# A change to a kernel

A Trainium2 kernel in raw Bass. Each change is traced through the code before it is run; then its result is given, and at the end why.

## The inputs

From the reference program:

~~~python
kernel_name = 'mk_decoder_postln_d2_seqx_r4_19e76b'
~~~

The reference program's inputs, by name, type and shape:

~~~text
x: float32 [4, 512, 512]
fside_BxS2xS2_0: float32 [4, 512, 512]
ctx_1024: float32 [4, 512, 256]
L0_attn_in_proj_w: float32 [2048, 512]
L0_attn_conv_w: float32 [1024, 4]
L0_attn_conv_b: float32 [1024]
L0_attn_x_proj_w: float32 [160, 1024]
L0_attn_dt_proj_w: float32 [1024, 128]
L0_attn_dt_proj_b: float32 [1024]
L0_attn_A_log: float32 [1024, 16]
L0_attn_D: float32 [1024]
L0_attn_out_proj_w: float32 [512, 1024]
L0_ffn_w_gate: float32 [2048, 512]
L0_ffn_w_up: float32 [2048, 512]
L0_ffn_w_down: float32 [512, 2048]
L1_attn_mu_x: float32 [512]
L1_attn_Wx1: float32 [512, 160]
L1_attn_Wx2: float32 [5, 32, 512]
L1_attn_Wr: float32 [512, 256]
L1_attn_Ww1: float32 [512, 64]
L1_attn_Ww2: float32 [64, 256]
L1_attn_bw: float32 [256]
L1_attn_Wk: float32 [512, 256]
L1_attn_Wv: float32 [512, 512]
L1_attn_Wg: float32 [512, 512]
L1_attn_bonus: float32 [32, 8]
L1_attn_gn_w: float32 [16]
L1_attn_gn_b: float32 [16]
L1_attn_Wo: float32 [512, 512]
L1_xattn_in_proj_w: float32 [512, 256]
L1_xattn_conv_w: float32 [512, 1, 4]
L1_xattn_conv_b: float32 [512]
L1_xattn_x_proj_w: float32 [48, 512]
L1_xattn_dt_proj_w: float32 [512, 16]
L1_xattn_dt_proj_b: float32 [512]
L1_xattn_A_log: float32 [512, 16]
L1_xattn_D: float32 [512]
L1_ffn_Wr: float32 [512, 8]
L1_ffn_Wg: float32 [8, 512, 352]
L1_ffn_Wu: float32 [8, 512, 352]
L1_ffn_Wd: float32 [8, 352, 512]
L1_ffn_Sg: float32 [512, 1408]
L1_ffn_Su: float32 [512, 1408]
L1_ffn_Sd: float32 [1408, 512]
L1_ffn_Wsg: float32 [512, 1]
~~~

## The kernel

This version passes the check below. Parts that the changes do not touch are left out, as marked.

~~~python
from contextlib import ExitStack, contextmanager
from itertools import zip_longest
import concourse.bass as bass
from concourse import mybir
F32 = mybir.dt.float32
BF16 = mybir.dt.bfloat16
ALU = mybir.AluOpType
ACT = mybir.ActivationFunctionType
AX = mybir.AxisListType
P = 128
T = 512
HT = T // 2
KM = 4
# ... lines 14 to 23 left out
J0, KI0, TR0 = 8, 4, 128
J1, KI1, TR1 = 4, 2, 16
FFN_TILES = 16
NEXP, FEXP = 8, 352
# ... lines 28 to 48 left out
W_FFN = 0
W_MIX = W_FFN + hidden_slots(FFN_TILES)
W_PROJ = W_MIX + 8
W_WO = W_PROJ + 6
# ... lines 53 to 55 left out
NSLOTS = W_PREP1 + 5
def hidden_columns(tiles):
    columns = [2 * KM * P] * tiles + [0] * (hidden_slots(tiles) - tiles)
    for p in range(down_pieces(tiles)):
# ... lines 60 to 66 stand in the diff
for _name, _n in (("cw0", 4 * J0), ("cb0", J0), ("dtb0", J0), ("d0", J0), ("alog0", NST * J0),
                  ("cw1", 4 * J1), ("cb1", J1), ("dtb1", J1), ("d1", J1), ("alog1", NST * J1),
                  ("mu", KM), ("bw", 2), ("bonus", 2), ("gnw", KM), ("gnb", KM),
# ... lines 70 to 95 left out
class WeightStream:
# ... lines 97 to 99 left out
        self.at = {slot: n for n, slot in enumerate(order)}
# ... lines 101 to 103 left out
        if slot in self.at:
# ... lines 105 to 114 left out
    def wait(self, pe, slot):
        n = self.number(slot)
        pe.wait_ge(self.landed[n % RING], 16 * (n // RING + 1))
        return self.ring[:, n % RING, :, :]
    def done(self, slots=1):
        self.owed += slots
    def tell(self, product):
        if self.owed:
            product.then_inc(self.used, self.owed)
            self.owed = 0
class WeightSplitter:
    SEMAPHORES = [f"landed{i}" for i in range(SPLIT_RING)] + [f"stored{i}" for i in range(SPLIT_RING)] + ["high", "low_dve", "low_pool", "low_act", "rest"]
    def __init__(self, source, split, whole, parts, slots, pool_share, banks=None):
        self.source, self.split, self.whole, self.parts, self.slots = source, split, whole, parts, slots
# ... lines 129 to 131 left out
    def begin(self, sems):
        self.landed, self.stored = sems[0:SPLIT_RING], sems[SPLIT_RING:2 * SPLIT_RING]
        self.high_done, self.low_dve, self.low_pool, self.low_act, self.rest = sems[2 * SPLIT_RING:]
# ... lines 135 to 145 left out
    def rest_part(self, pe, n, ident, minus):
        before = sum(self.by_pe(i) for i in range(n))
# ... lines 148 to 150 left out
        for c in range(-(-self.columns[n] // T)):
            at = slice(c * T, min((c + 1) * T, self.columns[n]))
            bank = self.banks[:, c, 0:at.stop - at.start]
# ... lines 154 to 158 left out
        at = slice(0, self.columns[n])
        act.activation(self.parts[n % SPLIT_RING][:, 1, at], self.banks.rearrange("p c t -> p (c t)")[:, at], ACT.Copy).then_inc(self.low_act, 1)
    def move(self, sp, between=None):
# ... lines 162 to 181 left out
        at = slice(0, self.columns[n])
# ... lines 183 to 185 left out
        at = slice(0, self.columns[n])
# ... lines 187 to 190 left out
def high(x):
    flat = x.bitcast(BF16)
    if len(x.shape) == 3:
        return flat.rearrange("p k (t two) -> p k t two", two=2)[:, :, :, 1]
    return flat.rearrange("p (t two) -> p t two", two=2)[:, :, 1]
def low(engine, out, x):
    return engine.tensor_tensor(out, x, high(x), ALU.subtract)
def halves(region):
    return region.bitcast(BF16)
def product(k, pe, out, w, at, m, x_hi, x_lo, start, stop, rows=P, tell=False):
    rows = rows if isinstance(rows, slice) else slice(0, rows)
    w_hi, w_lo = w[rows, 0, at:at + m], w[rows, 1, at:at + m]
    mm = pe.matmul(out, w_hi, x_hi, start=start, stop=False)
    if tell:
        k.w.tell(mm)
    pe.matmul(out, w_hi, x_lo, start=False, stop=False)
    return pe.matmul(out, w_lo, x_hi, start=False, stop=stop)
def keep_busy(k, pe, bank, count):
    for _ in range(count):
        pe.matmul(k.ps[:, bank, :], k.identb, k.identb[:, None, :].broadcast_to([P, 4, P]), start=True, stop=True)
def stream_block(k, sp, slots_end, last=NSLOTS):
    k.w.load_until(sp, slots_end, RING - 1, last)
class ScanInputs:
    def __init__(self, k, which, source, banks, slots, dt_banks=None, row_banks=None, ready=False):
        self.ready = ready
        self.k, self.which, self.source, self.banks, self.slots = k, which, source, banks, slots
# ... lines 217 to 230 left out
    def bank(self, n):
        return self.k.ps[:, self.banks[n % 2], :]
# ... lines 233 to 240 left out
    def first_tap(self, act, j):
        if j >= 3:
            act.wait_ge(self.xs, j - 2)
        act.activation(self.v(j), self.source(j), ACT.Identity, bias=self.cb[:, j:j + 1],
                       scale=self.cw[:, 4 * j + 3:4 * j + 4]).then_inc(self.tap, 1)
# ... lines 246 to 264 left out
        act.activation(self.row(r), self.row_bank(r), ACT.Copy, scale=16.0).then_inc(self.row_in, 1)
# ... lines 266 to 307 left out
        for out, at, m, done in ((self.bank(0)[0:self.TR, :], n * width, self.TR, self.ts_mm),
                                 (self.bank(1), n * width + self.TR, P, self.bcs_mm)):
# ... lines 310 to 316 left out
        wt = self.weights(pe, "dt")
        at = 0 if self.which == 0 else 2 * KM * P
# ... lines 319 to 341 left out
        at = P * (r // GRP)
# ... lines 343 to 348 left out
        xsplit, proj, copied = [k.sem(f"start_{n}") for n in ("xsplit", "proj", "copied")]
        s = ScanInputs(k, 0, lambda j: k.projected[:, j, :], (4, 5), {"low": W_PREP0, "dt": W_PREP0 + 1})
        blk = ctx.enter_context(nc.Block())
        @blk.sync
        def _(sp):
            k.w.load_until(sp, slot, RING, last)
            def more_weights(n):
                if n in (2, 4):
                    k.w.load_until(sp, slot, RING + n // 2, last)
            splitter.move(sp, more_weights)
# ... lines 359 to 400 left out
        def _(pool):
            s.build_spread(pool)
            for n in range(early):
                splitter.low_part(pool, n)
            for j in range(J0):
                s.split_x(pool, j)
            for n in range(early, count):
                splitter.low_part(pool, n)
# ... lines 409 to 421 left out
def second_preparation(nc, k, slot, last, sources, store=None):
    with ExitStack() as ctx:
        def sem(name):
            return k.sem(f"second_{name}")
        xsplit, proj, copied, gproj, gated, gsplit, mgate, msplit = [
            sem(n) for n in ("xsplit", "proj", "copied", "gproj", "gated", "gsplit", "mgate", "msplit")]
        ctx_in, res_in, weights_in, stored = [sem(n) for n in ("ctx_in", "res_in", "weights_in", "stored")]
# ... lines 429 to 439 left out
        blk = ctx.enter_context(nc.Block())
# ... lines 441 to 582 left out
            def gate(j):
                if here:
                    dve.wait_ge(gated, j + 1)
                dve.tensor_tensor(k.y0[:, j, :], k.y0[:, j, :], gates_in[:, j, :], ALU.mult).then_inc(mgate, 1)
# ... lines 587 to 617 left out
def hidden_and_scan(nc, k, tag, tiles, slot, which, gated, last, splitter=None, early=()):
    J = None if which is None else (J0, J1)[which]
# ... lines 620 to 623 left out
    NB = len(k.states)
# ... lines 625 to 627 left out
        def sem(name):
            return k.sem(f"{tag}_{name}")
# ... lines 630 to 638 left out
        hidlo, xsplit, down, taken = [sem(n) for n in ("hidlo", "xsplit", "down", "taken")]
        dt_mm, dtx_mm, decay, others = [sem(n) for n in ("dt_mm", "dtx_mm", "decay", "others")]
# ... lines 641 to 643 left out
        inp, scanned, read, reduced, yout = [sem(n) for n in ("inp", "scanned", "read", "reduced", "yout")]
        blk = ctx.enter_context(nc.Block())
# ... lines 646 to 675 left out
        def _(sp):
            stream_block(k, sp, slot + (hidden_slots(tiles) if tiles else 0), last)
            if splitter:
                splitter.move(sp)
# ... lines 680 to 918 left out
        def _(pool):
            for s in range(blocks):
                pool.wait_ge(scanned, s + 1)
                pool.tensor_tensor(quartet(s), quartet(s), k.out_rows, ALU.mult).then_inc(read, 1)
# ... lines 923 to 971 left out
        xc = self.k.xc
# ... lines 973 to 984 left out
def layer_norm(nc, k, tag, parts, slots_end, last, store=None, load=None, ranges=(), residual=None):
    with ExitStack() as ctx:
        stored, loaded, ranged = [k.sem(f"{tag}_{n}") for n in ("stored", "loaded", "ranged")]
        norm = LayerNorm(k, tag, parts, k.xr if residual is None else residual, [k.ps[:, 4 + h, 0:HT] for h in range(2)],
                         [k.ps[:, 6 + h, 0:HT] for h in range(2)])
        blk = ctx.enter_context(nc.Block())
# ... lines 991 to 1002 left out
        def _(pe):
            norm.means(pe)
            norm.variances(pe)
            keep_busy(k, pe, 0, 20)
        @blk.scalar
        def _(act):
            norm.squares(act)
            norm.factors(act)
        @blk.vector
        def _(dve):
            norm.sums(dve)
            norm.centred(dve)
            for dst, src in ranges:
                dve.tensor_reduce(dst, src, AX.X, ALU.max, apply_absolute_value=True).then_inc(ranged, 1)
            norm.scaled(dve)
# ... lines 1018 to 1021 left out
        blk = ctx.enter_context(nc.Block())
        @blk.sync
        def _(sp):
            stream_block(k, sp, slots_end, last)
# ... lines 1026 to 1049 left out
        def _(pool):
            s.build_spread(pool)
# ... lines 1052 to 1064 left out
def quant_linear(nc, k, tag, kt, xt, wt, w_range, hidden, slots_end, last):
    with ExitStack() as ctx:
        def sem(name):
            return k.sem(f"{tag}_{name}")
# ... lines 1069 to 1073 left out
        blk = ctx.enter_context(nc.Block())
# ... lines 1075 to 1082 left out
        H = R[:, 12800:14848].rearrange("p (c t) -> p c t", t=T)
        A = k.xc[:, :, :]
# ... lines 1085 to 1088 left out
        def _(sp):
            stream_block(k, sp, slots_end, last)
        @blk.vector
        def _(dve):
# ... lines 1093 to 1117 left out
            for p in range(4):
                rows = slice(2 * p, 2 * p + 2)
# ... lines 1120 to 1127 left out
            for oc in range(4):
                dve.wait_ge(mm_done, oc + 1)
                dst = H[:, oc, :] if hidden else A[:, oc, :]
# ... lines 1131 to 1137 left out
        def _(act):
            act.activation(k.warm, k.eps, ACT.Sqrt).then_inc(warm, 1)
# ... lines 1140 to 1142 left out
            for c in range(kt):
                act.activation(ws[:, c, :], wt[:, c, :], ACT.Copy, scale=col(4)[:, c:c + 1]).then_inc(smooth_w, 1)
            act.wait_ge(sc, 1)
            for c in range(8):
                act.activation(q1[:, c, :], k.ps[:, c, 0:n], ACT.Identity, bias=k.magic[:, 0:1],
                               scale=col(8, 8)[:, c:c + 1]).then_inc(rounded, 1)
            for s in range(2):
                for f in range(0, kt, 1 + s):
                    act.wait_ge(back, s * kt + f + 1)
                    act.activation(qT[:, s, f, :], psb[:, 4 * s + f, 0:T], ACT.Copy).then_inc(copied, 1)
            act.wait_ge(scale_bc, 1)
            act.activation(k.row[:], k.ps[:, 4, :], ACT.Copy).then_inc(bc_copied, 1)
            if hidden:
                act.preload_act_table(ACT.Silu)
                act.wait_ge(out, 2)
                act.activation(A[:, 0:2, :], H[:, 0:2, :], ACT.Silu).then_inc(hsilu, 1)
        @blk.tensor
        def _(pe):
# ... lines 1161 to 1189 left out
            for oc in range(4):
                for f in range(kt):
                    mm = pe.matmul(k.ps[:, oc, :], qT[:, 1, f, oc * P:(oc + 1) * P], qT[:, 0, f, :], start=(f == 0), stop=(f == kt - 1))
# ... lines 1193 to 1351 stand in the diff
                                        k.rr[:, g % 2, None, :].broadcast_to([P, b - a, T]), ALU.mult)
        def share(g):
# ... lines 1354 to 1438 stand in the diff
                    mm = pe.matmul(k.ps[:, 4 + i, :], sel, high(k.vv[row, m, :]), start=True, stop=False)
                    if i == 0:
                        k.w.tell(mm)
                    mm = pe.matmul(k.ps[:, 4 + i, :], sel, k.vv_lo[row, m, :], start=False, stop=True)
                mm.then_inc(vb, 1)
            def reduce(g):
                m, q = divmod(g, 2)
                pe.wait_ge(prod, g + 1)
                if m == 1:
                    pe.wait_ge(bv, KM)
                if m >= 2:
                    pe.wait_ge(osum, m - 1)
                for i in range(4):
                    if i == share(g):
                        pe.wait_ge(own_prod, g + 1)
# ... lines 1454 to 1483 stand in the diff
            return k.sem(f"close_{name}")
        mean, cent, sq, var, ln, rs, gat, nrm, out, gsplit, scaled = [
            sem(n) for n in ("mean", "cent", "sq", "var", "ln", "rs", "gat", "nrm", "out", "gsplit", "scaled")]
        mixed, turned, zg, yz = [sem(n) for n in ("mixed", "turned", "zg", "yz")]
# ... lines 1488 to 1494 left out
        blk = ctx.enter_context(nc.Block())
        o = k.oo
        S = k.xc[:, 0, :]
# ... lines 1498 to 1501 left out
        def first_rows(engine, step):
            for g in range(4):
                engine.dma_start(k.da[step][32 * g:32 * g + 32, 0, 1:T], k.dt0[32 * step:32 * step + 32, 0, 1:T]).then_inc(first_in[step], 16)
        @blk.sync
        def _(sp):
            stream_block(k, sp, W_MOE, last)
            if ahead:
                sp.wait_ge(s.dtsum, 1)
                for step in range(2):
                    first_rows(sp, step)
                sp.wait_ge(first_in[1], 64)
        @blk.tensor
        def _(pe):
            def mix(c):
                wt = k.w.wait(pe, W_WO + c // 2)
                pe.wait_ge(gsplit, c + 1)
# ... lines 1518 to 1522 left out
                if c == KM - 1:
                    mm.then_inc(mixed, 1)
# ... lines 1525 to 1580 left out
        def _(act):
            def share(c):
                act.activation(k.offset[:, c, :], k.gg[:, c, :], ACT.Copy, scale=k.gnb[:, c:c + 1])
                act.activation(k.gg[:, c, :], k.gg[:, c, :], ACT.Copy, scale=k.gnw[:, c:c + 1]).then_inc(scaled, 1)
# ... lines 1585 to 1663 left out
        def _(dve):
# ... lines 1665 to 1723 left out
            mx, key_max = buf(1, 1), buf(2, 1)
# ... lines 1725 to 1756 left out
def set_constants(nc, k, params_src, squares_src, loads):
    with ExitStack() as ctx:
        p_in, ready, rate, neg, loaded = [k.sem(f"const_{n}") for n in ("p_in", "ready", "rate", "neg", "loaded")]
        blk = ctx.enter_context(nc.Block())
        @blk.sync
        def _(sp):
            sp.dma_start(k.params[:], params_src).then_inc(p_in, 16)
            sp.dma_start(k.squares[:], squares_src).then_inc(p_in, 16)
            for dst, src in loads:
                sp.dma_start(dst, src).then_inc(loaded, 16)
            sp.wait_ge(loaded, 16 * len(loads))
        @blk.gpsimd
        def _(pool):
            pool.memset(k.da[0][:, :, 0:1], 0.0)
            pool.memset(k.da[1][:, :, 0:1], 0.0).then_inc(ready, 1)
            pool.memset(k.magic[:], ROUND)
            pool.memset(k.eps[:], EPS_LN).then_inc(ready, 1)
        @blk.scalar
        def _(act):
            act.wait_ge(p_in, 32)
            act.activation(k.a0, k.a0, ACT.Exp)
            act.activation(k.a1, k.a1, ACT.Exp).then_inc(rate, 1)
# ... lines 1779 to 1791 left out
        blk = ctx.enter_context(nc.Block())
        @blk.sync
        def _(sp):
            splitter.move(sp)
        @blk.scalar
        def _(act):
            for n in range(len(splitter.slots)):
                splitter.high_part(act, n)
        @blk.vector
        def _(dve):
            for n in range(len(splitter.slots)):
                if not splitter.by_pool(n):
                    splitter.low_part(dve, n)
        @blk.gpsimd
        def _(pool):
            for n in range(len(splitter.slots)):
                if splitter.by_pool(n):
                    splitter.low_part(pool, n)
def decoder(nc, xT, guwT, ctxT, wstream, params, squares, out):
    with ExitStack() as ctx:
# ... lines 1812 to 1820 left out
        k.delta, k.vv, k.gg, k.oo = [tiles(r0, i * 2048, 4) for i in range(4)]
        k.rr, k.kk, k.ew, k.rbk = [tiles(r0, 8192 + i * 1024, 2) for i in range(4)]
        k.lowrank = r0[0:64, 12288:12288 + T]
        k.junk = r0[:, 12800:12801]
        k.y1, k.dt1, k.dtx1 = [tiles(r1, i * 2048, 4) for i in range(3)]
        k.z = tiles(r1, 5120, 2)
        k.xn, k.xn_lo = tiles(r1, 2048, KM), halves(r1[:, 4096:5120]).rearrange("p (c t) -> p c t", t=T)
        k.projected = tiles(r0, 12288, J0)
# ... lines 1829 to 1831 left out
        k.z_lo = halves(r0[:, 13568:14080]).rearrange("p (i t) -> p i t", t=T)
        k.zrow = lambda i: k.z[32 * (i % 4):32 * (i % 4) + 32, i // 4, :]
        k.zrow_lo = lambda i: k.z_lo[32 * (i % 4):32 * (i % 4) + 32, i // 4, :]
        k.lowrank_lo = halves(r0[0:64, 13312:13568])
        k.next_x = tiles(r0, 12288, KM)
        k.xr, k.xc = [sb(n, [P, KM, T]) for n in ("xr", "xc")]
        k.ctxT = sb("ctxTs", [P, 2, T])
        k.da = [sb(f"da{i}", [P, GRP, T]) for i in range(2)]
        k.hh = [sb(f"hh{i}", [P, GRP * T + 8]) for i in range(2)]
# ... lines 1841 to 1847 stand in the diff
        k.stage = [r1[:, 5120:5632], r1[:, 5632:6144], k.bc[:, 5120:5632], k.bc[:, 5632:6144]]
        k.guw_range, k.ctx_range = r0[:, 14848:14848 + KM], r0[:, 14848 + KM:14848 + KM + 2]
        k.first_x_lo = halves(k.bc[:, 6144:7168]).rearrange("p (c t) -> p c t", t=T)
        k.y_lo = halves(k.hh[1][:, 0:2048]).rearrange("p (c t) -> p c t", t=T)
        k.row = sb("row", [P, T])
# ... lines 1853 to 1858 stand in the diff
        k.states = [k.hh[0][:, 0:GRP * T], k.hh[1][:, 0:GRP * T], k.bc[:, 4096:4096 + GRP * T], k.bc[:, 6144:6144 + GRP * T],
                    r0[:, 12288:12288 + GRP * T], r0[:, 14336:14336 + GRP * T]]
# ... lines 1861 to 1864 left out
        k.eps = sb("eps", [P, 1])
# ... lines 1866 to 1878 left out
        k.mu, k.bw, k.bonus, k.gnw, k.gnb = [param(n) for n in ("mu", "bw", "bonus", "gnw", "gnb")]
        k.wr, k.rank, k.pick = param("wr"), param("rank"), param("pick")
        ring = ctx.enter_context(nc.sbuf_tensor("ring", [P, RING, 2, SLOT], BF16))[:, :, :, :]
        k.gates_dram = nc.dram_tensor("gates_dram", (P, J0, T), F32, kind="Internal").ap()
        wsplit = nc.dram_tensor("wsplit", (NSLOTS, P, 2, SLOT), BF16, kind="Internal").ap()
        k.ps = ctx.enter_context(nc.psum_tensor("ps", [P, 8, T], F32))[:, :, :]
        @contextmanager
        def cleared(order=None):
            with ExitStack() as own:
                held, outer = [], k.sem
                def sem(name):
                    held.append(own.enter_context(nc.semaphore(name)))
                    return held[-1]
# ... lines 1892 to 1898 left out
                    def _(pool):
                        for s in held[0::4]:
                            pool.sem_clear(s)
                    @blk.scalar
                    def _(act):
                        for s in held[1::4]:
                            act.sem_clear(s)
                    @blk.vector
                    def _(dve):
                        for s in held[2::4]:
                            dve.sem_clear(s)
                    @blk.sync
                    def _(sp):
                        for s in held[3::4]:
                            sp.sem_clear(s)
        k.sem = None
# ... lines 1915 to 1932 left out
        def sequence(b, ahead):
            last = NSLOTS if ahead else W_PREP1
            skipped = [] if ahead else [*range(W_PROJ, W_WO), *range(W_PREP0, W_MOE)]
            with cleared([n for n in range(last) if n not in skipped]):
                with cleared():
# ... lines 1938 to 1940 left out
                    quant_linear(nc, k, "q1", 2, k.xc[:, 0:2, :], k.ctxT, k.ctx_range, False, W_FFN, last)
                    norm_and_steps(nc, k, "ln1", k.xc, W_FFN, last)
# ... lines 1943 to 1952 stand in the diff
                                    early=[(k.ctxT, ctxT[b + 1]), (k.dt0, k.gates_dram)] if ahead else ())
                    if not ahead:
# ... lines 1955 to 1961 left out
def _cols(a, n):
    return a.reshape(n, P, -1).transpose(1, 0, 2).reshape(P, -1)
def _tiles(np, w, kt, ot, out_major=True):
    t = w.reshape(kt, P, ot, P)
    return (t.transpose(1, 2, 0, 3) if out_major else t.transpose(1, 0, 2, 3)).reshape(P, kt * ot * P)
def _slots(np, i):
    def pad(*parts):
        s = np.zeros((P, SLOT), np.float32)
        at = 0
        for p in parts:
            s[:p.shape[0], at:at + p.shape[1]] = p
            at += p.shape[1]
        return s
    def split(w, cols, n):
        return [pad(w[:, j * cols:min((j + 1) * cols, w.shape[1])]) for j in range(n)]
# ... lines 1977 to 1987 left out
    def hidden(g, u, d):
# ... lines 1989 to 1993 left out
        for p in range(down_pieces(n)):
            slot, at = down_place(n, p)
# ... lines 1996 to 2000 left out
    wx2 = i["L1_attn_Wx2"]
    def at_rows(n):
# ... lines 2003 to 2015 stand in the diff
    low0 = low_tiles(i["L0_attn_x_proj_w"], J0, TR0)
    s += [pad(*low0[:6]), pad(i["L0_attn_dt_proj_w"].T, *low0[6:])]
# ... lines 2018 to 2025 left out
def _params(np, i):
    v = {
# ... lines 2028 to 2035 left out
        "rank": np.tile(np.arange(NEXP, 0, -1, dtype=np.float32), (P, 1)),
        "pick": np.eye(32, dtype=np.float32).reshape(32, 2, GRP, GRP).transpose(2, 0, 1, 3).reshape(P, 2 * GRP),
    }
    return np.ascontiguousarray(np.concatenate([v[n].reshape(P, PARAMS[n][1]) for n in PARAMS], axis=1))
def kernel(**inputs):
# ... lines 2041 to 2045 left out
    xT = turned(i["x"], KM)
# ... lines 2047 to 2064 left out
~~~

## The check

Each version is built for the chip and then run in the instruction-level simulator with its race detector on. The run must end, and the outputs must be finite and agree with the reference within bounds. A version can fail by a data race, a semaphore race, a deadlock, NaN or inf, wrong values, a read of memory that it has not written, or a refusal by the build. The simulator fills memory that was never written with NaN and refuses most reads of bytes that still belong to an earlier tile. The race detector takes semaphore waits and drains, with what follows from them, as order. Queue order serves between TensorE's matmuls and transposes, except in the row-tile case below; on another engine it does not order a compute instruction's write after an earlier compute instruction's read, whatever the distance. It also counts as data races, when nothing orders them, two engines on one PSUM bank and 32-partition quadrant, reads included; two matmuls from different row tiles of one tiling mode into one bank and quadrant; and two Pool instructions in which different Q7 cores both read or both write the same 16 partitions, the cores being counted from each operand's start partition. A wait on an engine's compute instruction covers its earlier compute instructions. Most reads of SBUF or PSUM bytes last written under another tensor's name are refused, padding included.

## Change 1, to the kernel above

~~~diff
--- before.py
+++ after.py
@@ -60,7 +60,7 @@
         slot, at = down_place(tiles, p)
         columns[slot] = max(columns[slot], at + KM * P)
     return columns
-SLOT_COLUMNS = (hidden_columns(FFN_TILES) + [640, 1536, 1024, 1536, 1536, 1024, 1536, 1024] + [1536, 1536, 1024] * 2 + [1024] * 2
+SLOT_COLUMNS = (hidden_columns(FFN_TILES) + [1152, 1024, 512, 1536, 1536, 1024, 1024, 1024] + [1536, 1536, 1024] * 2 + [1024] * 2
                 + [1536] * 2 + hidden_columns(MOE_TILES) + [1024, 1536, J1 * (TR1 + P) + J1 * P, 1536, 1024])
 PARAMS = {}
 _at = 0
@@ -1193,159 +1193,27 @@
                 mm.then_inc(mm_done, 1)
             if hidden:
                 keep_busy(k, pe, 5, 10)
-def mix_inputs(nc, k, slot, last):
+def mix_batch(nc, k, ahead, last, next_x):
     with ExitStack() as ctx:
-        dl, mixed, msplit, zmm, zdone, zsplit = [k.sem(f"mixin_{n}") for n in ("delta", "mixed", "msplit", "zmm", "zdone", "zsplit")]
+        def sems(*names):
+            return [k.sem(f"mix_{n}") for n in names]
+        dl, mixed, xsplit, zmm, zdone, zsplit = sems("delta", "mixed", "xsplit", "zmm", "zdone", "zsplit")
+        mus, mult, added, msplit, lsplit, x_in = sems("mus", "mult", "added", "msplit", "lsplit", "x_in")
+        outp, taken = sems("outp", "taken")
+        rb, rz, decay, vb, kv, scanned, prod, red, zero, vsplit = sems(
+            "rb", "rz", "decay", "vb", "kv", "scanned", "prod", "red", "zero", "vsplit")
+        bon, bv, osum, own_prod, nsplit = sems("bon", "bv", "osum", "own_prod", "nsplit")
+        stored = sems("stored0", "stored1", "stored2", "stored3")
         blk = ctx.enter_context(nc.Block())
-        @blk.sync
-        def _(sp):
-            stream_block(k, sp, slot + 1, last)
-        @blk.vector
-        def _(dve):
-            dve.tensor_scalar(k.delta[:, :, 0:1], k.xr[:, :, 0:1], -1.0, None, ALU.mult).then_inc(dl, 1)
-            for c in range(KM + 1):
-                if c < KM:
-                    dve.tensor_tensor(k.delta[:, c, 1:T], k.xr[:, c, 0:T - 1], k.xr[:, c, 1:T], ALU.subtract).then_inc(dl, 1)
-                if c >= 1:
-                    dve.wait_ge(dl, c + 1)
-                    dve.scalar_tensor_tensor(out=k.mx[0][:, c - 1, :], in0=k.delta[:, c - 1, :], scalar=k.mu[:, c - 1:c],
-                                             in1=k.xr[:, c - 1, :], op0=ALU.mult, op1=ALU.add).then_inc(mixed, 1)
-            for i, rows in ((0, P), (1, 32)):
-                dve.wait_ge(zdone, i + 1)
-                low(dve, k.z_lo[0:rows, i, :], k.z[0:rows, i, :]).then_inc(zsplit, 1)
-        @blk.gpsimd
-        def _(pool):
-            for c in range(KM):
-                pool.wait_ge(mixed, c + 1)
-                low(pool, k.mx_lo[0][:, c, :], k.mx[0][:, c, :]).then_inc(msplit, 1)
-        @blk.tensor
-        def _(pe):
-            wt = k.w.wait(pe, slot)
-            keep_busy(k, pe, 2, 12)
-            for c in range(KM):
-                pe.wait_ge(msplit, c + 1)
-                for i in range(2):
-                    mm = product(k, pe, k.ps[0:(P, 32)[i], i, :], wt, c * 160 + i * P, (P, 32)[i], high(k.mx[0][:, c, :]),
-                                 k.mx_lo[0][:, c, :], c == 0, c == KM - 1, tell=(c == 0))
-                    if c == KM - 1:
-                        mm.then_inc(zmm, 1)
-            k.w.done()
-        @blk.scalar
-        def _(act):
-            for i, rows in ((0, P), (1, 32)):
-                act.wait_ge(zmm, i + 1)
-                act.activation(k.z[0:rows, i, :], k.ps[0:rows, i, :], ACT.Tanh).then_inc(zdone, 1)
-def mix_projections(nc, k, slot, last, next_x=None):
-    with ExitStack() as ctx:
-        mus, mult, added, msplit, outp, taken, lowr, lsplit, x_in = [
-            k.sem(f"mixp_{n}") for n in ("mus", "mult", "added", "msplit", "outp", "taken", "lowr", "lsplit", "x_in")]
-        blk = ctx.enter_context(nc.Block())
-        FIRST = {0: 0, 1: 2, 2: 5, 3: 7, 4: 11}
-        @blk.sync
-        def _(sp):
-            if next_x is not None:
-                sp.dma_start(k.xn, next_x).then_inc(x_in, 16)
-            stream_block(k, sp, slot + 7, last)
-            if next_x is not None:
-                sp.wait_ge(x_in, 16)
-        @blk.tensor
-        def _(pe):
-            def free_bank(n):
-                if n >= 4:
-                    pe.wait_ge(taken, n - 3)
-                return k.ps[:, 4 + n % 4, :]
-            slots = (slot, slot + 1, slot + 2, slot + 3, slot + 5)
-            def mixes(i):
-                wt = k.w.wait(pe, slots[i])
-                q = 32 * (i % 4)
-                for f in range(KM):
-                    if i >= 1:
-                        pe.wait_ge(mult, (i - 1) * KM + f + 1)
-                    product(k, pe, k.ps[:, f, :], wt, f * P, P, high(k.zrow(i)), k.zrow_lo(i), True, True,
-                            rows=slice(q, q + 32)).then_inc(mus, 1)
-            mixes(0)
-            for i in range(5):
-                if i + 1 < 5 and i != 3:
-                    mixes(i + 1)
-                wt = k.w.wait(pe, slots[i])
-                pe.wait_ge(msplit, KM * (i + 1))
-                m, m_lo = k.mx[i % 2], k.mx_lo[i % 2]
-                if i == 1:
-                    bank = free_bank(2)
-                    for c in range(KM):
-                        mm = product(k, pe, bank[0:64, :], wt, 512 + c * 64, 64, high(m[:, c, :]), m_lo[:, c, :],
-                                     c == 0, c == KM - 1, tell=(c == 0))
-                    mm.then_inc(outp, 1)
-                    pe.wait_ge(lsplit, 1)
-                    for o in range(2):
-                        mm = product(k, pe, free_bank(3 + o), wt, 768 + o * P, P, high(k.lowrank), k.lowrank_lo, True, True, rows=64)
-                        mm.then_inc(outp, 1)
-                    k.w.done()
-                    continue
-                for o in range(2 if i in (0, 2) else 4):
-                    if o == 2:
-                        wt = k.w.wait(pe, slots[i] + 1)
-                        if i == 3:
-                            mixes(4)
-                    at = 512 + (o % 2) * KM * P if o < 2 else (o - 2) * KM * P
-                    bank = free_bank(FIRST[i] + o)
-                    for c in range(KM):
-                        mm = product(k, pe, bank, wt, at + c * P, P, high(m[:, c, :]), m_lo[:, c, :], c == 0, c == KM - 1, tell=(c == 0))
-                    mm.then_inc(outp, 1)
-                    if o % 2 == 1:
-                        k.w.done()
-        @blk.vector
-        def _(dve):
-            for i in range(5):
-                for f in range(KM):
-                    dve.wait_ge(mus, i * KM + f + 1)
-                    if i >= 2 and f == 0:
-                        dve.wait_ge(outp, (2, 5, 7, 11)[i - 2])
-                    dve.tensor_tensor(k.mx[i % 2][:, f, :], k.delta[:, f, :], k.ps[:, f, :], ALU.mult).then_inc(mult, 1)
-                for f in range(KM):
-                    dve.wait_ge(added, i * KM + f + 1)
-                    low(dve, k.mx_lo[i % 2][:, f, :], k.mx[i % 2][:, f, :]).then_inc(msplit, 1)
-                if i == 1:
-                    dve.wait_ge(lowr, 1)
-                    low(dve, k.lowrank_lo, k.lowrank).then_inc(lsplit, 1)
-        @blk.gpsimd
-        def _(pool):
-            for i in range(5):
-                for f in range(KM):
-                    pool.wait_ge(mult, i * KM + f + 1)
-                    pool.tensor_tensor(k.mx[i % 2][:, f, :], k.mx[i % 2][:, f, :], k.xr[:, f, :], ALU.add).then_inc(added, 1)
-            if next_x is not None:
-                pool.wait_ge(x_in, 16)
-                for c in range(KM):
-                    low(pool, k.xn_lo[:, c, :], k.xn[:, c, :])
-        @blk.scalar
-        def _(act):
-            dst = [k.rr[:, 0, :], k.rr[:, 1, :], None, k.ew[:, 0, :], k.ew[:, 1, :], k.kk[:, 0, :], k.kk[:, 1, :]]
-            dst += [k.vv[:, o, :] for o in range(4)]
-            for n in range(15):
-                act.wait_ge(outp, n + 1)
-                bank = k.ps[:, 4 + n % 4, :]
-                if n == 2:
-                    act.activation(k.lowrank[:], bank[0:64, :], ACT.Tanh).then_inc(lowr, 1)
-                    act.wait_ge(lowr, 1)
-                    act.activation(k.junk[:, 0:1], k.eps[:, 0:1], ACT.Copy).then_inc(taken, 1)
-                elif n in (3, 4):
-                    act.activation(dst[n], bank, ACT.Exp, bias=k.bw[:, n - 3:n - 2]).then_inc(taken, 1)
-                elif n < 11:
-                    act.activation(dst[n], bank, ACT.Copy).then_inc(taken, 1)
-                else:
-                    act.activation(k.gg[:, n - 11, :], bank, ACT.Silu).then_inc(taken, 1)
-def mix_scan(nc, k, ahead, last):
-    with ExitStack() as ctx:
-        rb, rz, decay, vb, kv, scanned, prod, red, zero, vsplit = [
-            k.sem(f"mixs_{n}") for n in ("rb", "rz", "decay", "vb", "kv", "scanned", "prod", "red", "zero", "vsplit")]
-        bon, bv, osum, own_prod = [k.sem(f"mixs_{n}") for n in ("bon", "bv", "osum", "own_prod")]
-        proj, taken = [k.sem(f"mixs_{n}") for n in ("proj", "taken")]
-        stored = [k.sem(f"mixs_stored{i}") for i in range(4)]
-        blk = ctx.enter_context(nc.Block())
+        flat_xc = k.xc.rearrange("p c t -> p (c t)")
+        mx = [k.mx[0], k.mx[1], k.xc, k.mx[0], k.mx[1]]
+        mx_lo = [k.mx_lo[0], k.mx_lo[1], k.xc_lo, k.mx_lo[0], k.mx_lo[1]]
         G = 8
-        kvb = [k.bc[:, at:at + 2048] for at in (0, 2048, 6144)]
+        V0, G0, N0 = 7, 11, 15
+        kvb = [k.bc[:, 6144:8192], flat_xc, k.bc[:, 0:2048]]
         NB = len(kvb)
+        def bank(n):
+            return k.ps[:, 4 + n % 4 if n <= V0 else 2 + n % 2, :]
         def read_states(engine, g, a, b):
             quartet = lambda region: region.rearrange("p (v t) -> p v t", v=4)[:, a:b, :]
             return engine.tensor_tensor(quartet(kvb[g % NB]), quartet(k.hh[g % 2][:, 0:2048]),
@@ -1354,85 +1222,60 @@
             return 1 if g == G - 1 else 2
         def out_bank(m):
             return k.ps[:, m % 2, :]
-        def project_bank(n):
-            return k.ps[:, 2 + n % 2, :]
         def staged(j):
             return k.stage[j % 4]
         @blk.sync
         def _(sp):
+            stream_block(k, sp, W_MIX + 3, last)
+            if ahead:
+                sp.dma_start(k.xn, next_x).then_inc(x_in, 16)
             stream_block(k, sp, W_WO, last)
-        @blk.scalar
-        def _(act):
-            for q in range(2):
-                for i in range(4):
-                    a = act.activation(k.da[q][:, i, 1:T], k.ew[:, q, 1:T], ACT.Exp, scale=-1.0)
-                a.then_inc(decay, 1)
-            if ahead:
-                for n in range(J0):
-                    act.wait_ge(proj, n + 1)
-                    act.activation(k.projected[:, n, :], project_bank(n), ACT.Copy).then_inc(taken, 1)
-                for j in range(J0):
-                    act.wait_ge(proj, J0 + j + 1)
-                    if j >= 4:
-                        act.wait_ge(stored[j % 4], 16)
-                    act.activation(staged(j), project_bank(J0 + j), ACT.Silu).then_inc(taken, 1)
-                    act.wait_ge(taken, J0 + j + 1)
-                    act.dma_start(k.gates_dram[:, j, :], staged(j)).then_inc(stored[j % 4], 16)
-                for i in range(4):
-                    act.wait_ge(stored[i], 32)
-        @blk.gpsimd
-        def _(pool):
-            pool.memset(k.hh[0][:, 0:1], 0.0)
-            pool.memset(k.hh[1][:, 0:1], 0.0).then_inc(zero, 1)
-            pool.wait_ge(zero, 1)
-            pool.wait_ge(rz, 1)
-            for g in range(G):
-                pool.wait_ge(scanned, g + 1)
-                read_states(pool, g, 0, share(g)).then_inc(prod, 1)
-        @blk.vector
-        def _(dve):
-            def take_out(m):
-                dve.wait_ge(bv, m + 1)
-                dve.wait_ge(red, 2 * m + 2)
-                dve.tensor_tensor(k.oo[:, m, :], k.oo[:, m, :], out_bank(m), ALU.add).then_inc(osum, 1)
-            for m in range(KM):
-                low(dve, k.vv_lo[:, m, :], k.vv[:, m, :]).then_inc(vsplit, 1)
-            for q in range(2):
-                dve.scalar_tensor_tensor(out=k.rbk[:, q, :], in0=k.rr[:, q, :], scalar=k.bonus[:, q:q + 1], in1=k.kk[:, q, :],
-                                         op0=ALU.mult, op1=ALU.mult).then_inc(rb, 1)
-            dve.wait_ge(rb, 2)
-            dve.memset(k.rr[:, :, 0:1], 0.0).then_inc(rz, 1)
-            dve.wait_ge(zero, 1)
-            for g in range(G):
-                q = g % 2
-                dve.wait_ge(vb, g + 1)
-                if g >= NB:
-                    dve.wait_ge(red, g - NB + 1)
-                dve.tensor_tensor(kvb[g % NB].rearrange("p (v t) -> p v t", v=4), k.ps[:, 4:8, :],
-                                  k.kk[:, q, None, :].broadcast_to([P, 4, T]), ALU.mult).then_inc(kv, 1)
-                dve.wait_ge(kv, g + 1)
-                dve.wait_ge(decay, q + 1)
-                if g >= 2:
-                    dve.wait_ge(prod, g - 1)
-                    dve.wait_ge(own_prod, g - 1)
-                dve.tensor_tensor_scan(k.hh[g % 2][:, 1:2049], k.da[q][:, :, :].rearrange("p v t -> p (v t)"), kvb[g % NB], 0.0,
-                                       ALU.mult, ALU.add).then_inc(scanned, 1)
-                if g == 0:
-                    dve.wait_ge(bon, 1)
-                    for m in range(KM):
-                        dve.tensor_tensor(k.oo[:, m, :], k.vv[:, m, :], k.ps[:, 1, :], ALU.mult).then_inc(bv, 1)
-                dve.wait_ge(scanned, g + 1)
-                read_states(dve, g, share(g), 4).then_inc(own_prod, 1)
-                if q == 0 and g >= 2:
-                    take_out(g // 2 - 1)
-            take_out(KM - 1)
+            if ahead:
+                sp.wait_ge(x_in, 16)
         @blk.tensor
         def _(pe):
+            def project(n, slot, at, i):
+                wt = k.w.wait(pe, slot)
+                if n in (V0 + 1, V0 + 2):
+                    pe.wait_ge(mult, 5 * KM)
+                elif n >= 4:
+                    pe.wait_ge(taken, n - 3 if n <= V0 else n - 1)
+                x, x_lo = (mx[i], mx_lo[i]) if i is not None else (k.xn, k.xn_lo)
+                for c in range(KM):
+                    if i is None and n == N0:
+                        pe.wait_ge(nsplit, c + 1)
+                    elif i is not None:
+                        pe.wait_ge(msplit, KM * i + c + 1)
+                    mm = product(k, pe, bank(n), wt, at + c * P, P, high(x[:, c, :]), x_lo[:, c, :], c == 0, c == KM - 1, tell=(c == 0))
+                mm.then_inc(outp, 1)
+            def mixes(i):
+                wt = k.w.wait(pe, (W_MIX, W_MIX, W_MIX, W_MIX + 3, W_MIX + 4)[i])
+                q = 32 * (i % 4)
+                for f in range(KM):
+                    if i >= 1:
+                        pe.wait_ge(mult, (i - 1) * KM + f + 1)
+                    product(k, pe, k.ps[:, f, :], wt, (640 if i < 3 else 0) + f * P, P, high(k.zrow(i)), k.zrow_lo(i), True, True,
+                            rows=slice(q, q + 32), tell=(f == 0)).then_inc(mus, 1)
+            def value(o):
+                project(V0 + o, W_MIX + 4 + o // 2, (512 if o < 2 else 0) + o % 2 * KM * P, 3)
+                if o % 2 == 1:
+                    k.w.done()
+            def gate(o):
+                project(G0 + o, W_MIX + 6 + o // 2, o % 2 * KM * P, 4)
+                if o % 2 == 1:
+                    k.w.done()
+            def ahead_product(n):
+                j = n % J0
+                project(N0 + n, W_PROJ + n // J0 * 3 + j // 3, j % 3 * KM * P, None)
+                if j % 3 == 2 or j == J0 - 1:
+                    k.w.done()
             def spread(g):
                 m, q = divmod(g, 2)
                 pe.wait_ge(vsplit, m + 1)
                 if g >= 1:
                     pe.wait_ge(kv, g)
+                else:
+                    pe.wait_ge(taken, V0 + 1)
                 for i in range(4):
                     sel = k.key_rows_b[32 * i:32 * i + 32, q, :]
                     row = slice(32 * i, 32 * i + 32)
@@ -1454,30 +1297,199 @@
                     mm = pe.matmul(out_bank(m)[32 * i:32 * i + 32, :], k.key_sum[q][:, 0:32], kvb[g % NB][:, i * T:(i + 1) * T],
                                    start=(q == 0), stop=(q == 1), skip_group_check=True)
                 mm.then_inc(red, 1)
-            def project(n):
-                wt = k.w.wait(pe, W_PROJ + (n // J0) * 3 + n % J0 // 3)
-                if n >= 2:
-                    pe.wait_ge(taken, n - 1)
-                for c in range(KM):
-                    mm = product(k, pe, project_bank(n), wt, ((n % J0 % 3) * KM + c) * P, P, high(k.xn[:, c, :]), k.xn_lo[:, c, :],
-                                 c == 0, c == KM - 1, tell=(c == 0))
-                mm.then_inc(proj, 1)
-                if n % J0 % 3 == 2 or n % J0 == J0 - 1:
-                    k.w.done()
+            wt = k.w.wait(pe, W_MIX)
+            keep_busy(k, pe, 2, 12)
+            for c in range(KM):
+                pe.wait_ge(xsplit, c + 1)
+                for i in range(2):
+                    mm = product(k, pe, k.ps[0:(P, 32)[i], i, :], wt, c * 160 + i * P, (P, 32)[i], high(mx[0][:, c, :]),
+                                 mx_lo[0][:, c, :], c == 0, c == KM - 1, tell=(c == 0))
+                    if c == KM - 1:
+                        mm.then_inc(zmm, 1)
+            pe.wait_ge(zsplit, 1)
+            mixes(0)
+            mixes(1)
+            mixes(2)
+            k.w.done()
+            project(0, W_MIX + 1, 0, 0)
+            project(1, W_MIX + 1, KM * P, 0)
+            k.w.done()
+            mixes(3)
+            wt = k.w.wait(pe, W_MIX + 2)
+            for c in range(KM):
+                pe.wait_ge(msplit, KM + c + 1)
+                mm = product(k, pe, bank(2)[0:64, :], wt, c * 64, 64, high(mx[1][:, c, :]), mx_lo[1][:, c, :],
+                             c == 0, c == KM - 1, tell=(c == 0))
+            mm.then_inc(outp, 1)
+            pe.wait_ge(zsplit, 2)
+            mixes(4)
+            pe.wait_ge(lsplit, 1)
+            for o in range(2):
+                if o == 1:
+                    pe.wait_ge(taken, 1)
+                mm = product(k, pe, bank(3 + o), wt, 256 + o * P, P, high(k.lowrank), k.lowrank_lo, True, True, rows=64)
+                mm.then_inc(outp, 1)
+            k.w.done()
+            project(5, W_MIX + 3, 512, 2)
+            project(6, W_MIX + 3, 512 + KM * P, 2)
+            k.w.done()
+            value(0)
+            value(1)
             spread(0)
             pe.wait_ge(rb, 2)
             for half in range(2):
                 mm = pe.matmul(k.ps[:, 1, :], k.key_sum[half], k.rbk[:, half, :], start=(half == 0), stop=(half == 1))
             mm.then_inc(bon, 1)
+            work = [(value, 2), (value, 3)] + [(gate, o) for o in range(4)] + ([(ahead_product, n) for n in range(2 * J0)] if ahead else [])
+            given = 0
             for g in range(G):
                 if g + 1 < G:
                     spread(g + 1)
                 if g >= 1:
                     reduce(g - 1)
-                if ahead:
-                    project(2 * g)
-                    project(2 * g + 1)
+                until = max(len(work) * (g + 1) // G, min(3, len(work)))
+                for which, n in work[given:until]:
+                    which(n)
+                given = until
             reduce(G - 1)
+        @blk.scalar
+        def _(act):
+            dst = [k.rr[:, 0, :], k.rr[:, 1, :], None, k.ew[:, 0, :], k.ew[:, 1, :], k.kk[:, 0, :], k.kk[:, 1, :]]
+            dst += [k.vv[:, o, :] for o in range(4)]
+            def decays(q):
+                act.wait_ge(taken, 4 + q)
+                for i in range(4):
+                    a = act.activation(k.da[q][:, i, 1:T], k.ew[:, q, 1:T], ACT.Exp, scale=-1.0)
+                a.then_inc(decay, 1)
+            for i, rows in ((0, P), (1, 32)):
+                act.wait_ge(zmm, i + 1)
+                act.activation(k.z[0:rows, i, :], k.ps[0:rows, i, :], ACT.Tanh).then_inc(zdone, 1)
+            for n in range(N0):
+                act.wait_ge(outp, n + 1)
+                if n == 2:
+                    act.activation(k.lowrank[:], bank(n)[0:64, :], ACT.Tanh).then_inc(taken, 1)
+                elif n in (3, 4):
+                    act.activation(dst[n], bank(n), ACT.Exp, bias=k.bw[:, n - 3:n - 2]).then_inc(taken, 1)
+                elif n < G0:
+                    act.activation(dst[n], bank(n), ACT.Copy).then_inc(taken, 1)
+                else:
+                    act.activation(k.gg[:, n - G0, :], bank(n), ACT.Silu).then_inc(taken, 1)
+                if n in (4, 6):
+                    decays((n - 4) // 2)
+            if ahead:
+                for n in range(J0):
+                    act.wait_ge(outp, N0 + n + 1)
+                    act.activation(k.projected[:, n, :], bank(N0 + n), ACT.Copy).then_inc(taken, 1)
+                for j in range(J0):
+                    n = N0 + J0 + j
+                    act.wait_ge(outp, n + 1)
+                    if j >= 4:
+                        act.wait_ge(stored[j % 4], 16)
+                    act.activation(staged(j), bank(n), ACT.Silu).then_inc(taken, 1)
+                    act.wait_ge(taken, n + 1)
+                    act.dma_start(k.gates_dram[:, j, :], staged(j)).then_inc(stored[j % 4], 16)
+                for i in range(4):
+                    act.wait_ge(stored[i], 32)
+        @blk.gpsimd
+        def _(pool):
+            pool.memset(k.hh[0][:, 0:1], 0.0)
+            pool.memset(k.hh[1][:, 0:1], 0.0).then_inc(zero, 1)
+            for c in range(KM):
+                pool.wait_ge(mixed, c + 1)
+                low(pool, mx_lo[0][:, c, :], mx[0][:, c, :]).then_inc(xsplit, 1)
+            for i in range(5):
+                for f in range(KM):
+                    pool.wait_ge(mult, i * KM + f + 1)
+                    pool.tensor_tensor(mx[i][:, f, :], mx[i][:, f, :], k.xr[:, f, :], ALU.add).then_inc(added, 1)
+            for f in range(KM):
+                pool.wait_ge(added, 4 * KM + f + 1)
+                low(pool, mx_lo[4][:, f, :], mx[4][:, f, :]).then_inc(msplit, 1)
+            if ahead:
+                pool.wait_ge(x_in, 16)
+                for c in range(KM):
+                    low(pool, k.xn_lo[:, c, :], k.xn[:, c, :]).then_inc(nsplit, 1)
+            pool.wait_ge(zero, 1)
+            pool.wait_ge(rz, 1)
+            for g in range(G):
+                pool.wait_ge(scanned, g + 1)
+                read_states(pool, g, 0, share(g)).then_inc(prod, 1)
+        @blk.vector
+        def _(dve):
+            def times(i):
+                for f in range(KM):
+                    dve.wait_ge(mus, i * KM + f + 1)
+                    if i in (3, 4) and f == 0:
+                        dve.wait_ge(outp, i - 1)
+                    dve.tensor_tensor(mx[i][:, f, :], k.delta[:, f, :], k.ps[:, f, :], ALU.mult).then_inc(mult, 1)
+            def split(i):
+                for f in range(KM):
+                    dve.wait_ge(added, i * KM + f + 1)
+                    low(dve, mx_lo[i][:, f, :], mx[i][:, f, :]).then_inc(msplit, 1)
+            def split_value(m):
+                dve.wait_ge(taken, V0 + m + 1)
+                low(dve, k.vv_lo[:, m, :], k.vv[:, m, :]).then_inc(vsplit, 1)
+            def bonus(m):
+                dve.wait_ge(taken, V0 + m + 1)
+                dve.tensor_tensor(k.oo[:, m, :], k.vv[:, m, :], k.ps[:, 1, :], ALU.mult).then_inc(bv, 1)
+            def take_out(m):
+                dve.wait_ge(bv, m + 1)
+                dve.wait_ge(red, 2 * m + 2)
+                dve.tensor_tensor(k.oo[:, m, :], k.oo[:, m, :], out_bank(m), ALU.add).then_inc(osum, 1)
+            dve.tensor_scalar(k.delta[:, :, 0:1], k.xr[:, :, 0:1], -1.0, None, ALU.mult).then_inc(dl, 1)
+            for c in range(KM + 1):
+                if c < KM:
+                    dve.tensor_tensor(k.delta[:, c, 1:T], k.xr[:, c, 0:T - 1], k.xr[:, c, 1:T], ALU.subtract).then_inc(dl, 1)
+                if c >= 1:
+                    dve.wait_ge(dl, c + 1)
+                    dve.scalar_tensor_tensor(out=mx[0][:, c - 1, :], in0=k.delta[:, c - 1, :], scalar=k.mu[:, c - 1:c],
+                                             in1=k.xr[:, c - 1, :], op0=ALU.mult, op1=ALU.add).then_inc(mixed, 1)
+            for i, rows in ((0, P), (1, 32)):
+                dve.wait_ge(zdone, i + 1)
+                low(dve, k.z_lo[0:rows, i, :], k.z[0:rows, i, :]).then_inc(zsplit, 1)
+            times(0)
+            times(1)
+            split(0)
+            times(2)
+            split(1)
+            times(3)
+            dve.wait_ge(taken, 3)
+            low(dve, k.lowrank_lo, k.lowrank).then_inc(lsplit, 1)
+            split(2)
+            times(4)
+            split(3)
+            dve.wait_ge(taken, 7)
+            for q in range(2):
+                dve.scalar_tensor_tensor(out=k.rbk[:, q, :], in0=k.rr[:, q, :], scalar=k.bonus[:, q:q + 1], in1=k.kk[:, q, :],
+                                         op0=ALU.mult, op1=ALU.mult).then_inc(rb, 1)
+            dve.wait_ge(rb, 2)
+            dve.memset(k.rr[:, :, 0:1], 0.0).then_inc(rz, 1)
+            split_value(0)
+            dve.wait_ge(zero, 1)
+            for g in range(G):
+                q = g % 2
+                dve.wait_ge(vb, g + 1)
+                if g >= NB:
+                    dve.wait_ge(red, g - NB + 1)
+                dve.tensor_tensor(kvb[g % NB].rearrange("p (v t) -> p v t", v=4), k.ps[:, 4:8, :],
+                                  k.kk[:, q, None, :].broadcast_to([P, 4, T]), ALU.mult).then_inc(kv, 1)
+                if q == 0 and g + 2 < G:
+                    split_value(g // 2 + 1)
+                dve.wait_ge(kv, g + 1)
+                dve.wait_ge(decay, q + 1)
+                if g >= 2:
+                    dve.wait_ge(prod, g - 1)
+                    dve.wait_ge(own_prod, g - 1)
+                dve.tensor_tensor_scan(k.hh[g % 2][:, 1:2049], k.da[q][:, :, :].rearrange("p v t -> p (v t)"), kvb[g % NB], 0.0,
+                                       ALU.mult, ALU.add).then_inc(scanned, 1)
+                if g < 2:
+                    dve.wait_ge(bon, 1)
+                    bonus(2 * g)
+                    bonus(2 * g + 1)
+                dve.wait_ge(scanned, g + 1)
+                read_states(dve, g, share(g), 4).then_inc(own_prod, 1)
+                if q == 0 and g >= 2:
+                    take_out(g // 2 - 1)
+            take_out(KM - 1)
 def close_batch(nc, k, ahead, last):
     with ExitStack() as ctx:
         def sem(name):
@@ -1841,7 +1853,6 @@
         k.bc = sb("bc", [P, 8192])
         k.mx = [tiles(k.bc, i * 2048, 4) for i in range(2)]
         k.mx_lo = [halves(k.bc[:, 4096 + i * 1024:5120 + i * 1024]).rearrange("p (c t) -> p c t", t=T) for i in range(2)]
-        k.vv_lo = k.mx_lo[0]
         k.first_x = tiles(k.bc, 4096, 4)
         k.guw = k.first_x
         k.offset = tiles(k.bc, 5120, KM)
@@ -1853,6 +1864,7 @@
         held_more = sb("held_more", [P, CHUNK, T], BF16)
         k.dtx_now = k.ctxT
         held_ctx = halves(sb("held_first", [P, 2 * T])).rearrange("p (c t) -> p c t", t=T)
+        k.vv_lo, k.xc_lo = held_ctx, held_more
         k.held_lo = [held_ctx[:, i, :] for i in range(CHUNK)] + [held_more[:, i, :] for i in range(CHUNK)]
         k.ffn_t = [k.row, r0[:, 1024:1024 + T]]
         k.moe_t = [k.row, r1[:, 5632:5632 + T]]
@@ -1943,10 +1955,8 @@
                 with cleared():
                     hidden_and_scan(nc, k, "ffn", FFN_TILES, W_FFN, 1, False, last)
                     layer_norm(nc, k, "ln2", k.xc, W_MIX, last)
-                    mix_inputs(nc, k, W_MIX, last)
-                    mix_projections(nc, k, W_MIX + 1, last, xT[b + 1] if ahead else None)
+                    mix_batch(nc, k, ahead, last, xT[b + 1] if ahead else None)
                 with cleared():
-                    mix_scan(nc, k, ahead, last)
                     close_batch(nc, k, ahead, last)
                 with cleared():
                     hidden_and_scan(nc, k, "moe", MOE_TILES, W_MOE, 0 if ahead else None, True, last,
@@ -2003,13 +2013,13 @@
         a = np.zeros((P, T), np.float32)
         a[32 * (n % 4):32 * (n % 4) + 32] = wx2[n]
         return a
-    s += [pad(_cols(i["L1_attn_Wx1"], KM)),
-          pad(at_rows(0), _tiles(np, i["L1_attn_Wr"], KM, 2)),
-          pad(at_rows(1), _cols(i["L1_attn_Ww1"], KM), i["L1_attn_Ww2"]),
-          pad(at_rows(2), _tiles(np, i["L1_attn_Wk"], KM, 2))]
+    s += [pad(_cols(i["L1_attn_Wx1"], KM), at_rows(0) + at_rows(1) + at_rows(2)),
+          pad(_tiles(np, i["L1_attn_Wr"], KM, 2)),
+          pad(_cols(i["L1_attn_Ww1"], KM), i["L1_attn_Ww2"]),
+          pad(at_rows(3), _tiles(np, i["L1_attn_Wk"], KM, 2))]
     for n, name in ((3, "L1_attn_Wv"), (4, "L1_attn_Wg")):
         w = _tiles(np, by_v(i[name]), KM, 4)
-        s += [pad(at_rows(n), w[:, 0:1024]), pad(w[:, 1024:2048])]
+        s += [pad(at_rows(4), w[:, 0:1024]) if n == 3 else pad(w[:, 0:1024]), pad(w[:, 1024:2048])]
     wo = i["L1_attn_Wo"].reshape(32, 16, T).transpose(1, 0, 2).reshape(T, T)
     s += split(_tiles(np, x_part, KM, J0), SLOT, 3) + gates0
     s += split(_tiles(np, wo, KM, 4, False), 1024, 2)
~~~

### Trace

1. The hunks, in order.
   - `SLOT_COLUMNS`: new widths for the eight mix slots.
   - Three blocks (`mix_inputs`, `mix_projections`, `mix_scan`) become one `mix_batch`, so the barriers between them go. It brings new semaphores, `mx`/`mx_lo` of five entries with `k.xc`/`k.xc_lo` third, `kvb` in `bc[6144:8192]`, `xc` and `bc[0:2048]`, and `bank(n)` = 4+n%4 up to n=7, then 2+n%2.
   - Queues: PE runs z, mixes, projections and scan in one stream. ACT, Pool and DVE are merged to match.
   - `vv_lo` moves to `held_ctx`, and `xc_lo` is `held_more`.
   - The call in `sequence` changes, and so does the host packing of the slots.

2. Widths against packing. W_MIX holds 4·160 = 640 columns of Wx1 plus 512 of `at_rows`, which is 1152. W_MIX+1 holds Wr at 1024. W_MIX+2 holds 256 + 256 = 512. W_MIX+3 holds 512 + 1024 = 1536. W_MIX+4 is 512 + 1024 = 1536 and +5 is 1024. +6 and +7 are 1024 each. The list reads [1152, 1024, 512, 1536, 1536, 1024, 1024, 1024]. The three summed `at_rows` occupy rows 0–31, 32–63 and 64–95, so they do not collide. `mixes` reads at 640 for i<3 and at 0 for i=3,4. This agrees.

3. The opening of the PE stream. For each c, the z products write `k.ps[0:128, 0, :]` and `k.ps[0:32, 1, :]`. At c=3 each raises `zmm`, to 1 and then 2. ACT does
   `act.wait_ge(zmm, i + 1)` and `act.activation(k.z[0:rows, i, :], k.ps[0:rows, i, :], ACT.Tanh).then_inc(zdone, 1)`.
   So its first Tanh reads bank 0 and its second reads bank 1, partitions 0–31.

4. What stands between these reads and the next writes of banks 0 and 1? PE goes on with `pe.wait_ge(zsplit, 1)` and `mixes(0)`. `zsplit` reaches 1 from DVE's `low(dve, k.z_lo[0:rows, i, :], ...)` at i=0, behind `dve.wait_ge(zdone, 1)`. `zdone` = 1 is completion of the first Tanh. This orders the bank 0 read before PE's f=0 write.

5. At f=1, `mixes(0)` writes `k.ps[:, 1, :]`, all four quadrants of bank 1. The guard `if i >= 1: pe.wait_ge(mult, ...)` is skipped for i=0. `k.w.wait(pe, W_MIX)` concerns only the weight slot and was already met.
   Could `zsplit` = 1 imply the second Tanh? No: DVE waits for `zdone` 2 only before its second `low`, which gives `zsplit` 2. PE waits for 2 much later, before `mixes(4)`.
   Could ACT be ordered otherwise? Its second Tanh is held only by `zmm` 2, a wait on PE's earlier products, and nothing leads back to PE. PE's f=1 write and ACT's bank 1 read therefore have no order. They share bank 1, quadrant 0. The Trainium skill's PSUM page says a TensorE write and a ScalarE read on one bank and quadrant collide, and asks for a semaphore guard by bank × quadrant. In the old code the mixes stood in a later block, after `mix_inputs` had ended.

6. Is timing a rescue? The second Tanh would start soon after the first, while DVE's split and three matmuls on bank 0 come first on the other path. Its read may be over in practice, but the detector takes only waits and drains as order, and none covers this pair.

7. Mixes and DVE, for deadlock. DVE runs times 0, times 1, split 0, times 2, split 1, times 3, the lowrank split, split 2, times 4, split 3. PE's `mixes(1)` waits mult 1–4, `mixes(2)` waits 5–8, and `project(0)` needs msplit 1–4 from split 0. `mixes(3)` needs mult 9–12 from times 2. Times 3 waits outp 2, which comes from project(1), ahead of `mixes(3)`. Times 4 waits outp 3, from the low-rank product, which needs split 1. `mixes(4)` then needs times 3, which has run. No cycle is seen.

8. Projection banks. n=0..3 use 4–7. n=4 waits taken 1, before bank 4 is reused. n=5,6,7 wait taken 2,3,4. n=8,9 go to banks 2,3 after `mult` 20, the last mix reads. n=10 waits taken 9 and n=11 waits 10. `spread(0)` waits taken 8, which frees banks 4–7. The bonus product in bank 1 follows project(8) and its `mult` 20 wait. These close.

9. Scan reuse. `kvb[1]` is `xc`, last read by projections 5 and 6. DVE writes it after `vb` 2, a later PE product. `kvb[2]` is `mx[0]`: values 2 and 3 are issued in trip g=0, where `until` is 3 in both the ahead case (22 items) and the other (6 items). `spread(2)` comes in trip g=1, so `vb` 3 follows them. `reduce(2)` writes bank 1 after `bv` 4, reached in trip g=1 of DVE before `own_prod` 2. `reduce(4)` and later wait `osum`. These close.

10. Aliases. `stage` 0 and 1 lie on `z`, and `projected` lies on `lowrank` and `z_lo`. ACT writes them only after outp 16 or more, behind every PE read of them. `held_ctx` has 4 tiles of T for `vv_lo`. `CHUNK` and `RING` are left out, so the depth of `xc_lo` and how far loads run ahead rest on unseen lines.

11. Weighing. The one definite fault is in steps 4 and 5: `mixes(0)` writes bank 1 with only `zsplit` 1 behind it, while ACT's second Tanh reads that bank. It is unordered on every schedule and is met early in the first batch. No deadlock or build refusal shows in the printed lines. The forecast is a data race on PSUM bank 1.

Verdict before the run: it fails with a data race (chance of passing: 7 in 100).

### Result

The version failed with a data race.

~~~text
PsumBankConflict: PSUM bank conflict (core 0): PE WRITE(ps) and the earlier Activation READ(ps) both use PSUM bank 1, partitions 0-31, and nothing orders them: the earlier instruction is Activation instruction #464 and engine PE is only synchronized with Activation instructions through #463.
Prior Instruction I-6018 : ACT Activation wait:S[mix_zmm]>=2 out=[dt.float32@r1_set+5632:[[6144, 32], [1, 512]]] in=[dt.float32@ps_set+512:[[4096, 32], [1, 512]], 0, 1, 0] func=ActivationFunctionType.Tanh  update:S[mix_zdone]++1
Current Instruction I-5331 :  PE Matmult out=[dt.float32@ps_set+512:[[4096, 128], [1, 512]]] in=[dt.bfloat16@r1_set+10241:[[12288, 32], [2, 512]], dt.bfloat16@ring_set+768:[[9216, 32], [1, 128]]] start_tensor_calc=True stop_tensor_calc=False tile_size=(32, 128) tile_position=(0, 0) 
~~~

## Trying a fix

Step 5 found this: PE's bank 1 write (I-5331) is ordered only through Activation #463, while #464 (I-6018) is the second Tanh. PE must wait for `zdone` 2. A related slip: Pool's last `msplit` increments can satisfy PE's waits for 13 to 16 before `split(3)` ends.

~~~diff
--- before.py
+++ after.py
@@ -1308,4 +1308,5 @@
                         mm.then_inc(zmm, 1)
             pe.wait_ge(zsplit, 1)
+            pe.wait_ge(zdone, 2)
             mixes(0)
             mixes(1)
@@ -1402,4 +1403,5 @@
                     pool.wait_ge(mult, i * KM + f + 1)
                     pool.tensor_tensor(mx[i][:, f, :], mx[i][:, f, :], k.xr[:, f, :], ALU.add).then_inc(added, 1)
+            pool.wait_ge(msplit, 4 * KM)
             for f in range(KM):
                 pool.wait_ge(added, 4 * KM + f + 1)
~~~

`zdone` 2 covers both Tanh reads before any mix writes banks 0 or 1. Both Tanh need only `zmm`, already issued, so no cycle forms. Pool's wait for `msplit` 16 puts increments 17 to 20 after all of DVE's; `split(3)` needs only `added` 16, which Pool issued earlier. The remaining risk is in unprinted lines: the ring depth, `CHUNK`, and the weight loads, now waited for out of order. Chance of passing: 77 in 100.

The patched version passed the check.

The run confirms that the two waits together pass the check; the patched version was not run on a chip. The `zdone` wait cures the bank fault. The `msplit` hunk was not tested alone, so its need rests on the code. It gives up the overlap of Pool's last split with `split(3)`, and `mixes(0)` at f=0 now waits for the second Tanh too. The forecast's "`split(3)` needs only `added` 16" is false: it also stands behind `times(4)`, which waits for `mus` 17 to 20 and `outp` 3. No cycle follows, since Pool's last additions precede its new wait.

## Why change 1 failed

The deciding rule is on the Trainium skill's PSUM page: a TensorE write and a ScalarE read on one bank and quadrant at once raise `PSUM_COLLISION` and can return wrong data. A chip would be harmed if they overlapped. The block boundary between `mix_inputs` and `mix_projections` protected them before. For `msplit`, an uncounted increment is safe only when ordered after the wait or after the counted increments.

The trace in hindsight. Steps 4 and 5 decided it. Step 11 is false in "The one definite fault": by the code there are two. DVE's `split(3)` and Pool's `low(pool, mx_lo[4][:, f, :], ...)` both raise `msplit`. Pool's last splits stand behind its own additions, which wait for `mult` 17 to 20, and `split(3)` stands behind `times(4)`. Both can start once `times(4)` is done, and nothing orders Pool's increments after those of `split(3)`. Step 7 looked for deadlock only and did not follow PE's waits in `value`; the patched version makes Pool wait for `msplit` 16 first. The failing run says nothing about this second fault, since it stopped at the first, and the passing run had both mended. Step 10 left `CHUNK` and `RING` open as unseen lines.

To carry over. When blocks are merged and the barrier between them goes, check for each PSUM bank and quadrant that the new first writer is ordered after the last read by another engine, directly or through other waits. A semaphore that follows only an earlier read does not give that order. Where two engines raise one semaphore, check that each increment a wait does not count is ordered after that wait or after the increments it counts.
